# A change to a kernel

A Trainium2 kernel in Tile for eight cores. Each change is traced through the code before it is run; then its result is given, and at the end why.

## The inputs

From the reference program:

~~~python
kernel_name = 'mk_decoder_postln_d1_seqx_r8_9d1c9c'
~~~

The reference program's inputs, by name, type and shape, before any split over the cores:

~~~text
x: bfloat16 [4, 256, 512]
ctx_4096: bfloat16 [4, 1601, 512]
mask_1x1xSxS2_ff0: bfloat16 [1, 1, 256, 1601]
L0_attn_w_gate: bfloat16 [1376, 512]
L0_attn_w_up: bfloat16 [1376, 512]
L0_attn_w_down: bfloat16 [512, 1376]
L0_xattn_Wq: bfloat16 [4096, 512]
L0_xattn_Wk: bfloat16 [1024, 512]
L0_xattn_Wv: bfloat16 [1024, 512]
L0_xattn_Wo: bfloat16 [512, 4096]
L0_xattn_q_norm_w: bfloat16 [128]
L0_xattn_k_norm_w: bfloat16 [128]
L0_ffn_route_w: bfloat16 [8, 512]
L0_ffn_A: bfloat16 [8, 16, 512]
L0_ffn_Bw: bfloat16 [8, 512, 16]
~~~

## The kernel

This version passes the check below.

~~~python
from contextlib import ExitStack
from concourse import mybir
import concourse.bass as bass
from concourse.masks import make_identity
from concourse.replica_groups import get_cc_xor_peer_info, get_dma_mask_from_physical
from concourse.libnrt import logical_to_physical_core_id, PhysicalAddress
AF = mybir.ActivationFunctionType
ALU = mybir.AluOpType
BF = mybir.dt.bfloat16
F32 = mybir.dt.float32
CORES = [list(range(8))]
I = 1376
KEEP = I - I // 2
NKT = 13
NK = 1601
EPS = 1e-5
VW = 130
def input_shard_spec():
    pair = ("core_a", "core_b")
    return {
        "x": (pair, "hbm", None),
        "ctx_4096": (pair, None, None),
        "L0_xattn_Wq": ("hbm", None),
        "L0_xattn_Wk": ("hbm", None),
        "L0_xattn_Wv": ("hbm", None),
        "L0_xattn_Wo": (None, "hbm"),
    }
def kernel(tc, ins, outs):
    nc = tc.nc
    ET = mybir.EngineType
    with ExitStack() as es:
        sb = es.enter_context(tc.tile_pool(name="sb", bufs=1))
        wk2 = es.enter_context(tc.tile_pool(name="wk2", bufs=2))
        psS = es.enter_context(tc.tile_pool(name="psS", bufs=3, space=bass.MemoryType.PSUM))
        psO = es.enter_context(tc.tile_pool(name="psO", bufs=2, space=bass.MemoryType.PSUM))
        psM = es.enter_context(tc.tile_pool(name="psM", bufs=3, space=bass.MemoryType.PSUM))
        hbm = nc.sync.partition_id() % 2
        es.enter_context(tc.manual_schedule(engines={ET.PE, ET.Activation, ET.DVE, ET.Pool, ET.SP}))
        x_nat = sb.tile([128, 512], BF, name="x_nat")
        xT = sb.tile([128, 4, 128], BF, name="xT")
        wgT = sb.tile([128, 4, I], BF, name="wgT", tag="big0")
        wuT = sb.tile([128, 4, I], BF, name="wuT", tag="big1")
        wdT = sb.tile([128, 11, 512], BF, name="wdT", tag="wdwo")
        wkT = sb.tile([128, 4, 512], BF, name="wkT")
        wvT = sb.tile([128, 4, 512], BF, name="wvT")
        cT = sb.tile([128, 4, 1664], BF, name="cT")
        wqT = sb.tile([128, 4, 2048], BF, name="wqT")
        aT = sb.tile([128, 4, 128], BF, name="aT")
        rw_nat = sb.tile([8, 512], BF, name="rw_nat")
        bw_nat = sb.tile([128, 4, 8, 16], BF, name="bw_nat")
        qw = sb.tile([128, 1], BF, name="qw")
        kw = sb.tile([128, 1], BF, name="kw")
        mk_nat = sb.tile([128, 2, NK], BF, name="mk_nat", tag="mo")
        em_nat = sb.tile([128, 2, NKT * 128], BF, name="em_nat")
        emT = sb.tile([128, 2, NKT, 128], BF, name="emT")
        ld = nc.sync
        ctx = ins["ctx_4096"]
        wd = ins["L0_attn_w_down"]
        wq = ins["L0_xattn_Wq"]
        msk = ins["mask_1x1xSxS2_ff0"][0, 0]
        quarters = [(0, 352), (352, 704), (704, 1040), (1040, I)]
        kchunks = [(0, 512), (512, 1024), (1024, 1536), (1536, 1664)]
        ld.dma_start_transpose(out=wkT[:], in_=ins["L0_xattn_Wk"][:, :])
        ld.dma_start_transpose(out=cT[:, :, 0:512], in_=ctx[0, 0:512, :])
        ld.dma_start_transpose(out=xT[:], in_=ins["x"][0])
        for c0, c1 in quarters:
            ld.dma_start_transpose(out=wgT[:, :, c0:c1], in_=ins["L0_attn_w_gate"][c0:c1])
        ld.dma_start_transpose(out=cT[:, :, 512:1024], in_=ctx[0, 512:1024, :])
        ld.dma_start_transpose(out=wuT[:], in_=ins["L0_attn_w_up"][:, :])
        ld.dma_start_transpose(out=cT[:, :, 1024:1536], in_=ctx[0, 1024:1536, :])
        ld.dma_start_transpose(out=cT[:, :, 1536:1664], in_=ctx[0, NK - 128:NK, :])
        ld.dma_start_transpose(out=wvT[:], in_=ins["L0_xattn_Wv"][:, :])
        ld.dma_start(out=mk_nat[:, 0, :], in_=msk[bass.ds(hbm * 128, 128), :])
        ld.dma_start(out=mk_nat[:, 1, :], in_=msk[bass.ds(128 - hbm * 128, 128), :])
        ld.dma_start_transpose(out=wdT[:, 0:10, :], in_=wd[:, 0:1280])
        ld.dma_start_transpose(out=wdT[:, 10:11, :], in_=wd[:, I - 128:I])
        ld.dma_start(out=x_nat[:], in_=ins["x"][0])
        ld.dma_start_transpose(out=wqT[:, :, 0:1024], in_=wq[0:1024])
        ld.dma_start(out=qw[:], in_=ins["L0_xattn_q_norm_w"].rearrange("(p o) -> p o", o=1))
        ld.dma_start(out=kw[:], in_=ins["L0_xattn_k_norm_w"].rearrange("(p o) -> p o", o=1))
        ident = sb.tile([128, 128], BF, name="ident")
        make_identity(nc, ident[:])
        ones = sb.tile([128, 1], BF, name="ones")
        nc.gpsimd.memset(ones[:], 1.0)
        epsb = sb.tile([128, 1], F32, name="epsb")
        nc.gpsimd.memset(epsb[:], EPS)
        iota8 = sb.tile([128, 8], F32, name="iota8")
        for j in range(8):
            nc.gpsimd.memset(iota8[:, j:j + 1], float(j))
        NR = 10
        pw = sb.tile([128, NR + 2], F32, name="pw")
        for r in range(NR + 2):
            nc.gpsimd.memset(pw[:, r:r + 1], 2.0 ** (-r) / I)
        vaug = sb.tile([128, NKT, 4, VW], BF, name="vaug")
        nc.gpsimd.memset(vaug[:, :, :, 128:129], 1.0)
        nc.gpsimd.memset(em_nat[:, :, 1536:1599], 0.0)
        kT = [sb.tile([128, 1664], BF, name=f"kT{g}") for g in range(4)]
        rk = sb.tile([128, 4, NKT], F32, name="rk")
        pend = []
        ssp = psO.tile([128, 512], F32, name="op", tag="o")
        def kgroup(g, c):
            c0, c1 = kchunks[c]
            kp = psS.tile([128, 512], F32, name="kp", tag="s")
            for k in range(4):
                nc.tensor.matmul(kp[:, 0:c1 - c0], lhsT=wkT[:, k, g * 128:(g + 1) * 128], rhs=cT[:, k, c0:c1], start=(k == 0), stop=(k == 3))
            nc.scalar.copy(out=kT[g][:, c0:c1], in_=kp[:, 0:c1 - c0])
        def ksq(g, c):
            c0, c1 = kchunks[c]
            sq = wk2.tile([128, 512], BF, name="sq", bufs=4)
            nc.gpsimd.tensor_tensor(out=sq[:, 0:c1 - c0], in0=kT[g][:, c0:c1], in1=kT[g][:, c0:c1], op=ALU.mult)
            pend.append((g, c, sq))
        def ssgroup():
            g, c, sq = pend.pop(0)
            c0, c1 = kchunks[c]
            for i in range((c1 - c0) // 128):
                kt = c0 // 128 + i
                nc.tensor.matmul(ssp[:, g * NKT + kt:g * NKT + kt + 1], lhsT=sq[:, i * 128:(i + 1) * 128], rhs=ones[:], start=True, stop=True)
        def vgroup(kt, eng):
            vp = psS.tile([128, 512], F32, name="vp", tag="s")
            for k in range(4):
                nc.tensor.matmul(vp[:], lhsT=cT[:, k, kt * 128:(kt + 1) * 128], rhs=wvT[:, k, :], start=(k == 0), stop=(k == 3))
            eng(out=vaug[:, kt, :, 0:128], in_=vp[:].rearrange("p (g d) -> p g d", g=4))
        nc.scalar.preload_act_table(AF.Silu)
        for g in range(4):
            kgroup(g, 0)
            ksq(g, 0)
        s = sb.tile([128, I], F32, name="s")
        a = sb.tile([128, I], F32, name="a")
        ab = sb.tile([128, I], BF, name="ab", tag="ab")
        asum = sb.tile([128, 5], F32, name="asum")
        for ci, (c0, c1) in enumerate(quarters):
            hp = psM.tile([128, 512], F32, name="hp", tag="m")
            for k in range(4):
                nc.tensor.matmul(hp[:, 0:c1 - c0], lhsT=xT[:, k, :], rhs=wgT[:, k, c0:c1], start=(k == 0), stop=(k == 3))
            nc.scalar.activation(s[:, c0:c1], hp[:, 0:c1 - c0], AF.Silu)
            nc.scalar.activation(a[:, c0:c1], s[:, c0:c1], AF.Abs, accum_out=asum[:, ci:ci + 1])
            nc.vector.tensor_copy(out=ab[:, c0:c1], in_=a[:, c0:c1])
        nc.scalar.preload_act_table_set("natural_log_exp_and_others")
        u = sb.tile([128, I], F32, name="u", tag="u")
        su = sb.tile([128, I], F32, name="su")
        nc.vector.reduce_sum(out=asum[:, 4:5], in_=asum[:, 0:4], axis=mybir.AxisListType.X)
        dl = sb.tile([128, NR + 2], F32, name="dl")
        nc.vector.tensor_scalar(out=dl[:], in0=pw[:], scalar1=asum[:, 4:5], scalar2=None, op0=ALU.mult)
        thr = sb.tile([128, NR + 2], F32, name="thr")
        cnt = sb.tile([128, NR + 2], F32, name="cnt")
        sg = sb.tile([128, NR + 2], F32, name="sg")
        junk = sb.tile([128, I], BF, name="junk")
        for r in range(NR):
            cur = dl[:, 0:1] if r == 0 else thr[:, r:r + 1]
            nc.vector.tensor_scalar(out=junk[:], in0=ab[:], scalar1=cur, scalar2=0.0, op0=ALU.is_gt, op1=ALU.add, accum_out=cnt[:, r:r + 1])
            nc.vector.tensor_scalar(out=sg[:, r:r + 1], in0=cnt[:, r:r + 1], scalar1=KEEP + 0.5, scalar2=-0.5, op0=ALU.is_gt, op1=ALU.add)
            nc.vector.scalar_tensor_tensor(out=thr[:, r + 1:r + 2], in0=sg[:, r:r + 1], scalar=dl[:, r:r + 1], in1=cur, op0=ALU.mult, op1=ALU.add)
        hi = sb.tile([128, 2], F32, name="hi")
        nc.vector.scalar_tensor_tensor(out=hi[:, 0:1], in0=thr[:, NR:NR + 1], scalar=1.0 + 1.01 * 2.0 ** -8, in1=dl[:, NR:NR + 1], op0=ALU.mult, op1=ALU.add)
        nc.vector.tensor_scalar(out=hi[:, 1:2], in0=hi[:, 0:1], scalar1=-1.0, scalar2=None, op0=ALU.mult)
        def ugroup(ci):
            c0, c1 = [(0, 512), (512, 1024), (1024, I)][ci]
            up = psM.tile([128, 512], F32, name="up", tag="m")
            for k in range(4):
                nc.tensor.matmul(up[:, 0:c1 - c0], lhsT=xT[:, k, :], rhs=wuT[:, k, c0:c1], start=(k == 0), stop=(k == 3))
            nc.scalar.copy(out=u[:, c0:c1], in_=up[:, 0:c1 - c0])
            nc.gpsimd.tensor_tensor(out=su[:, c0:c1], in0=s[:, c0:c1], in1=u[:, c0:c1], op=ALU.mult)
        for g in range(4):
            kgroup(g, 1)
            ksq(g, 1)
            ssgroup()
        for ci in range(3):
            ugroup(ci)
            ssgroup()
        for g in range(4):
            kgroup(g, 2)
            ksq(g, 2)
            if g < 1:
                ssgroup()
        for g in range(4):
            kgroup(g, 3)
            ksq(g, 3)
        def mask_factor(t, h):
            if h == 0:
                nc.scalar.activation(em_nat[:, t, 0:768], mk_nat[:, t, 0:768], AF.Exp)
            else:
                nc.scalar.activation(em_nat[:, t, 768:1536], mk_nat[:, t, 768:1536], AF.Exp)
                nc.scalar.activation(em_nat[:, t, 1599:1664], mk_nat[:, t, 1536:NK], AF.Exp)
                ld.dma_start_transpose(out=emT[:, t], in_=em_nat[:, t, :])
        for i in range(4):
            vgroup(i, nc.scalar.copy)
            mask_factor(i // 2, i % 2)
        signs = sb.tile([128, I], BF, name="signs")
        nc.scalar.activation(signs[:], a[:], AF.Sign, bias=hi[:, 1:2], accum_out=cnt[:, NR:NR + 1])
        for kt in range(4, 7):
            vgroup(kt, nc.scalar.copy)
            ssgroup()
            ssgroup()
        ld.dma_start_transpose(out=wqT[:, :, 1024:2048], in_=wq[1024:2048])
        ld.dma_start_transpose(out=aT[:], in_=ins["L0_ffn_A"].rearrange("e r d -> (e r) d"))
        ld.dma_start(out=rw_nat[:], in_=ins["L0_ffn_route_w"][:, :])
        for c in range(4):
            ld.dma_start(out=bw_nat[:, c], in_=ins["L0_ffn_Bw"][:, c * 128:(c + 1) * 128, :].rearrange("e p r -> p e r"))
        low = sb.tile([128, I], F32, name="low", tag="big0")
        nc.vector.scalar_tensor_tensor(out=low[:], in0=a[:], scalar=hi[:, 0:1], in1=a[:], op0=ALU.is_le, op1=ALU.mult)
        m8 = sb.tile([128, 16], F32, name="m8")
        nc.vector.max(out=m8[:, 0:8], in_=low[:])
        nidx = sb.tile([128, 1], F32, name="nidx")
        nc.vector.tensor_scalar(out=nidx[:], in0=cnt[:, NR:NR + 1], scalar1=-0.5, scalar2=float(KEEP - I // 2), op0=ALU.mult, op1=ALU.add)
        nc.vector.tensor_scalar(out=nidx[:], in0=nidx[:], scalar1=0.0, scalar2=7.0, op0=ALU.max, op1=ALU.min)
        nc.vector.scalar_tensor_tensor(out=m8[:, 8:16], in0=iota8[:], scalar=nidx[:], in1=m8[:, 0:8], op0=ALU.is_ge, op1=ALU.mult)
        tst = sb.tile([128, 1], F32, name="tst")
        nc.vector.reduce_max(out=tst[:], in_=m8[:, 8:16], axis=mybir.AxisListType.X)
        gu = sb.tile([128, I], BF, name="gu", tag="ab")
        nc.vector.scalar_tensor_tensor(out=gu[:, 0:768], in0=a[:, 0:768], scalar=tst[:], in1=su[:, 0:768], op0=ALU.is_gt, op1=ALU.mult)
        nc.vector.scalar_tensor_tensor(out=gu[:, 768:I], in0=a[:, 768:I], scalar=tst[:], in1=su[:, 768:I], op0=ALU.is_gt, op1=ALU.mult)
        nc.vector.memset(wdT[0:32, 10, :], 0.0)
        guT = sb.tile([128, 11, 128], BF, name="guT")
        for lo_, hi_ in ((0, 6), (6, 11)):
            tp = psM.tile([128, 8, 128], BF, name="tp", tag="m")
            for i in range(lo_, hi_):
                c0 = i * 128 if i < 10 else I - 128
                nc.tensor.transpose(tp[:, i - lo_, :], gu[:, c0:c0 + 128], ident[:])
            nc.scalar.copy(out=guT[:, lo_:hi_, :], in_=tp[:, 0:hi_ - lo_, :])
            vgroup(7 if lo_ == 0 else 8, nc.vector.tensor_copy)
        yp = psM.tile([128, 512], F32, name="yp", tag="m")
        for i in range(11):
            nc.tensor.matmul(yp[:], lhsT=guT[:, i, :], rhs=wdT[:, i, :], start=(i == 0), stop=(i == 10))
        woT = sb.tile([128, 16, 512], BF, name="woT", tag="wdwo")
        ld.dma_start_transpose(out=woT[:], in_=ins["L0_xattn_Wo"][:, :])
        def layernorm(src, dst, nm, fill=()):
            st = sb.tile([128, 6], F32, name=nm + "st")
            mv = sb.tile([128, 4], F32, name=nm + "mv")
            nc.vector.bn_stats(out=st[:], in_=src)
            nc.vector.bn_aggr(out=mv[:, 0:2], in_=st[:])
            nc.scalar.activation(mv[:, 2:3], mv[:, 1:2], AF.Ln, bias=epsb[:])
            nc.scalar.activation(mv[:, 3:4], mv[:, 2:3], AF.Exp, scale=-0.5)
            for d in dst:
                nc.vector.tensor_scalar(out=d, in0=src, scalar1=mv[:, 0:1], scalar2=mv[:, 3:4], op0=ALU.subtract, op1=ALU.mult)
        r1 = sb.tile([128, 512], F32, name="r1", tag="r")
        nc.vector.tensor_tensor(out=r1[:], in0=yp[:], in1=x_nat[:], op=ALU.add)
        x1 = sb.tile([128, 512], F32, name="x1")
        x1b = sb.tile([128, 512], BF, name="x1b")
        layernorm(r1[:], (x1b[:], x1[:]), "ln1")
        vgroup(9, nc.scalar.copy)
        vgroup(10, nc.scalar.copy)
        x1T = [sb.tile([128, 4, 128], BF, name=f"x1T{t}") for t in range(2)]
        tp = psM.tile([128, 8, 128], BF, name="tp", tag="m")
        for k in range(4):
            nc.tensor.transpose(tp[:, k, :], x1b[:, k * 128:(k + 1) * 128], ident[:])
        nc.scalar.copy(out=x1T[0][:], in_=tp[:, 0:4, :])
        while pend:
            ssgroup()
        lnk = sb.tile([128, 4, NKT], F32, name="lnk")
        def rk_all():
            nc.scalar.activation(lnk[:].rearrange("p g k -> p (g k)"), ssp[:, 0:4 * NKT], AF.Ln, scale=1.0 / 128, bias=epsb[:])
            nc.scalar.activation(rk[:].rearrange("p g k -> p (g k)"), lnk[:].rearrange("p g k -> p (g k)"), AF.Exp, scale=-0.5)
        wqk = sb.tile([128, 1], F32, name="wqk")
        nc.vector.scalar_tensor_tensor(out=wqk[:], in0=qw[:], scalar=128.0 ** -0.5, in1=kw[:], op0=ALU.mult, op1=ALU.mult)
        qT = {}
        oT = sb.tile([128, 2, 16, 128], BF, name="oT", tag="mo")
        units = [(0, 0), (0, 1), (1, 0), (1, 1), (1, 2), (1, 3), (0, 2), (0, 3)]
        class QProj:
            def __init__(self, t, g):
                self.t, self.g = t, g
            def mm(self):
                self.qp = psM.tile([128, 512], F32, name="qp", tag="m")
                for k in range(4):
                    nc.tensor.matmul(self.qp[:], lhsT=x1T[self.t][:, k, :], rhs=wqT[:, k, self.g * 512:(self.g + 1) * 512], start=(k == 0), stop=(k == 3))
            def sq(self, eng=None):
                self.qe = wk2.tile([128, 4, 128], BF, name="qe")
                nc.vector.tensor_copy(out=self.qe[:].rearrange("p j d -> p (j d)"), in_=self.qp[:])
                self.qj = wk2.tile([128, 4, 128], BF, name="qj")
                (eng or nc.gpsimd).tensor_tensor(out=self.qj[:], in0=self.qe[:], in1=self.qe[:], op=ALU.mult)
            def first(self):
                self.qe = self.qp[:].rearrange("p (j d) -> p j d", j=4)
                self.ssq = wk2.tile([128, 12], F32, name="ssq")
                qj = wk2.tile([128, 128], F32, name="qjf", bufs=1)
                for j in range(4):
                    nc.scalar.activation(qj[:], self.qe[:, j, :], AF.Square, accum_out=self.ssq[:, j:j + 1])
            def red(self):
                self.ssq = wk2.tile([128, 12], F32, name="ssq")
                nc.vector.reduce_sum(out=self.ssq[:, 0:4], in_=self.qj[:], axis=mybir.AxisListType.X)
            def rs(self):
                nc.scalar.activation(self.ssq[:, 4:8], self.ssq[:, 0:4], AF.Ln, scale=1.0 / 128, bias=epsb[:])
                nc.scalar.activation(self.ssq[:, 8:12], self.ssq[:, 4:8], AF.Exp, scale=-0.5)
            def nrm(self):
                self.qs = wk2.tile([128, 4, 128], BF, name="qs")
                nc.vector.tensor_tensor(out=self.qs[:], in0=self.qe[:] if hasattr(self, "qj") else self.qe, in1=self.ssq[:, 8:12].unsqueeze(2).to_broadcast([128, 4, 128]), op=ALU.mult)
            def tr(self):
                self.tq = psM.tile([128, 8, 128], BF, name="tq", tag="m")
                for j in range(4):
                    nc.tensor.transpose(self.tq[:, j, :], self.qs[:, j, :], ident[:])
            def ev(self):
                q = sb.tile([128, 512], BF, name=f"qT{self.t}{self.g}")
                nc.vector.tensor_scalar(out=q[:], in0=self.tq[:, 0:4, :].rearrange("p j d -> p (j d)"), scalar1=wqk[:], scalar2=None, op0=ALU.mult)
                qT[self.t, self.g] = q
        class PV:
            def __init__(self, t, g, P):
                self.t, self.g, self.P, self.i = t, g, P, 0
                self.op = [None, None]
            def mm(self, n):
                for _ in range(n):
                    if self.i == 52:
                        return
                    j, kt = divmod(self.i, NKT)
                    if self.i % 26 == 0:
                        self.op[j // 2] = psO.tile([128, 512], F32, name="op", tag="o")
                    nc.tensor.matmul(self.op[j // 2][:, (j % 2) * 129:(j % 2) * 129 + 129], lhsT=self.P[:, kt, j * 128:(j + 1) * 128], rhs=vaug[:, kt, self.g, 0:129], start=(kt == 0), stop=(kt == NKT - 1))
                    self.i += 1
            def nrm(self, h):
                if h == 0:
                    self.on = wk2.tile([128, 4, 128], BF, name="on")
                ov = self.op[h][:, 0:258].rearrange("p (b d) -> p b d", b=2)
                rd = wk2.tile([128, 2, 1], F32, name="rd")
                nc.vector.reciprocal(out=rd[:], in_=ov[:, :, 128:129])
                nc.vector.tensor_tensor(out=self.on[:, 2 * h:2 * h + 2, :], in0=ov[:, :, 0:128], in1=rd[:].to_broadcast([128, 2, 128]), op=ALU.mult)
            def tr(self):
                self.tq = psM.tile([128, 8, 128], BF, name="tq", tag="m")
                for j in range(4):
                    nc.tensor.transpose(self.tq[:, j, :], self.on[:, j, :], ident[:])
            def ev(self):
                nc.vector.tensor_copy(out=oT[:, self.t, self.g * 4:(self.g + 1) * 4, :], in_=self.tq[:, 0:4, :])
        def qk(t, g, kt, P):
            sp = psS.tile([128, 512], F32, name="sp", tag="s")
            nc.tensor.matmul(sp[:], lhsT=kT[g][:, kt * 128:(kt + 1) * 128], rhs=qT[t, g][:], start=True, stop=True)
            nc.scalar.activation(P[:, kt], sp[:], AF.Exp, scale=rk[:, g, kt:kt + 1])
        def em(t, kt, P):
            pv = P[:, kt].rearrange("p (j q) -> p j q", j=4)
            nc.vector.tensor_tensor(out=pv, in0=pv, in1=emT[:, t, kt].unsqueeze(1).to_broadcast([128, 4, 128]), op=ALU.mult)
        arT = sb.tile([128, 4, 136], BF, name="arT")
        bwT = sb.tile([128, 4, 128], BF, name="bwT")
        def prep_ar():
            nc.vector.tensor_copy(out=arT[:, :, 0:128], in_=aT[:])
            tp = psM.tile([128, 8, 128], BF, name="tp", tag="m")
            for k in range(4):
                nc.tensor.transpose(tp[:, k, 0:8], rw_nat[:, k * 128:(k + 1) * 128], ident[0:8, 0:8])
            nc.vector.tensor_copy(out=arT[:, :, 128:136], in_=tp[:, 0:4, 0:8])
        onesq = sb.tile([128, 128], BF, name="onesq")
        nc.gpsimd.memset(onesq[:], 1.0)
        cs = sb.tile([128, 136], F32, name="cs")
        def prep_cs():
            cp = psM.tile([128, 512], F32, name="cp", tag="m")
            for k in range(4):
                nc.tensor.matmul(cp[:, 0:136], lhsT=onesq[:], rhs=arT[:, k, :], start=(k == 0), stop=(k == 3))
            nc.vector.tensor_copy(out=cs[:], in_=cp[:, 0:136])
        def prep_bw():
            tp = psM.tile([128, 8, 128], BF, name="tp", tag="m")
            for c in range(4):
                nc.tensor.transpose(tp[:, c, :], bw_nat[:, c].rearrange("p e r -> p (e r)"), ident[:])
            nc.vector.tensor_copy(out=bwT[:], in_=tp[:, 0:4, :])
        q = QProj(*units[0])
        q.mm()
        q.first()
        q.rs()
        vgroup(11, nc.scalar.copy)
        q.nrm()
        rk_all()
        q.tr()
        q.ev()
        vgroup(12, nc.vector.tensor_copy)
        part = sb.tile([128, 512], F32, name="part")
        gat = cT[:].rearrange("p a b -> p (a b)")[:, 0:4096].rearrange("p (r d) -> p r d", r=8)
        cc = es.enter_context(tc.collective(replica_groups=CORES, shared_outs=[x1T[1][:], part[:], gat], sems=3))
        def to_partner(dst, src, sem):
            for arm in tc.SwitchCoreId([mybir.EngineType.Pool], n=512):
                p = get_cc_xor_peer_info(arm.logical, 1, node_id_4=arm.node_id_4)
                cc.remote_dma(dst, src, remote_sem=sem, pid=p.peer_pid, routing_id=p.peer_routing_id, dma_engine_mask=p.peer_dma_mask)
            cc.wait_inc(sem, 16, acquire=[dst])
        to_partner(x1T[1][:], x1T[0][:], cc.sems[0])
        mine = sb.tile([128, 512], F32, name="mine")
        xo = [None, None]
        def wo(t, g, first, last):
            if first:
                xo[t] = psM.tile([128, 512], F32, name="xo", tag="m")
            for j in range(4):
                nc.tensor.matmul(xo[t][:], lhsT=oT[:, t, g * 4 + j, :], rhs=woT[:, g * 4 + j, :], start=(first and j == 0), stop=(last and j == 3))
        pv = pvp = None
        for n, (t, g) in enumerate(units):
            P = sb.tile([128, NKT, 512], BF, name="P", tag=f"big{n % 2}")
            nq = QProj(*units[n + 1]) if n + 1 < len(units) else None
            at = {}
            if pvp:
                at.setdefault(1, []).append(lambda pvp=pvp: pvp.nrm(1))
                at.setdefault(4, []).append(pvp.tr)
                at.setdefault(4, []).append(pvp.ev)
            if nq and n == 0:
                for st_, f in ((0, nq.mm), (1, lambda: nq.sq(nc.vector)), (2, nq.red), (5, nq.rs), (6, nq.nrm), (9, nq.tr), (9, nq.ev)):
                    at.setdefault(st_, []).append(f)
            elif nq:
                for st_, f in ((0, nq.mm), (1, nq.sq), (4, nq.red), (6, nq.rs), (7, nq.nrm), (10, nq.tr), (10, nq.ev)):
                    at.setdefault(st_, []).append(f)
            if pv:
                at.setdefault(8, []).append(lambda pv=pv: pv.nrm(0))
            if n == 0:
                at.setdefault(4, []).append(prep_ar)
                at.setdefault(7, []).append(prep_bw)
                at.setdefault(10, []).append(prep_cs)
            for kt in range(NKT):
                qk(t, g, kt, P)
                if pv:
                    pv.mm(4)
                for f in at.get(kt, ()):
                    f()
                em(t, kt, P)
            pvp = pv
            pv = PV(t, g, P)
        pvp.nrm(1)
        pv.mm(26)
        pvp.tr()
        pvp.ev()
        pv.nrm(0)
        pv.mm(26)
        for gg in range(4):
            wo(1, gg, gg == 0, gg == 3)
        pv.nrm(1)
        nc.scalar.copy(out=mine[:], in_=xo[1][:])
        to_partner(part[:], mine[:], cc.sems[1])
        for gg in range(3):
            wo(0, gg, gg == 0, False)
        pv.tr()
        pv.ev()
        wo(0, 3, False, True)
        nc.vector.tensor_tensor(out=part[:], in0=part[:], in1=x1[:], op=ALU.add)
        halves = [(0, 256), (256, 512)]
        r2 = sb.tile([128, 512], F32, name="r2", tag="r")
        r2b = sb.tile([128, 512], BF, name="r2b")
        st2 = sb.tile([128, 2, 6], F32, name="st2")
        mv2 = sb.tile([128, 6], F32, name="mv2")
        x2T = sb.tile([128, 4, 128], BF, name="x2T")
        for h, (c0, c1) in enumerate(halves):
            nc.vector.tensor_tensor(out=r2[:, c0:c1], in0=xo[0][:, c0:c1], in1=part[:, c0:c1], op=ALU.add)
            nc.scalar.copy(out=r2b[:, c0:c1], in_=r2[:, c0:c1])
            tp = psM.tile([128, 8, 128], BF, name="tp", tag="m")
            for k in range(2):
                nc.tensor.transpose(tp[:, k, :], r2b[:, c0 + k * 128:c0 + (k + 1) * 128], ident[:])
            if h:
                for hh, (d0, d1) in enumerate(halves):
                    nc.vector.bn_stats(out=st2[:, hh, :], in_=r2[:, d0:d1])
                nc.vector.bn_aggr(out=mv2[:, 0:2], in_=st2[:])
                nc.vector.tensor_copy(out=x2T[:, 2:4, :], in_=tp[:, 0:2, :])
            else:
                nc.scalar.copy(out=x2T[:, 0:2, :], in_=tp[:, 0:2, :])
        nc.scalar.activation(mv2[:, 2:3], mv2[:, 1:2], AF.Ln, bias=epsb[:])
        nc.scalar.activation(mv2[:, 3:4], mv2[:, 2:3], AF.Exp, scale=-0.5)
        nc.scalar.activation(mv2[:, 4:5], mv2[:, 2:3], AF.Exp, scale=-1.0)
        nc.vector.tensor_scalar(out=mv2[:, 5:6], in0=mv2[:, 0:1], scalar1=-1.0, scalar2=None, op0=ALU.mult)
        fp = psM.tile([128, 512], F32, name="fp", tag="m")
        for k in range(4):
            nc.tensor.matmul(fp[:, 0:136], lhsT=x2T[:, k, :], rhs=arT[:, k, :], start=(k == 0), stop=(k == 3))
        fpn = sb.tile([128, 136], F32, name="fpn")
        nc.vector.scalar_tensor_tensor(out=fpn[:], in0=cs[:], scalar=mv2[:, 5:6], in1=fp[:, 0:136], op0=ALU.mult, op1=ALU.add)
        lmax = sb.tile([128, 2], F32, name="lmax")
        nc.vector.reduce_max(out=lmax[:, 0:1], in_=fpn[:, 128:136], axis=mybir.AxisListType.X)
        nc.vector.tensor_scalar(out=lmax[:, 1:2], in0=lmax[:, 0:1], scalar1=mv2[:, 4:5], scalar2=None, op0=ALU.mult)
        lg = sb.tile([128, 8], F32, name="lg")
        nc.vector.tensor_scalar(out=lg[:], in0=fpn[:, 128:136], scalar1=lmax[:, 0:1], scalar2=lmax[:, 1:2], op0=ALU.is_equal, op1=ALU.mult)
        wh = sb.tile([128, 8, 16], BF, name="wh")
        nc.vector.tensor_tensor(out=wh[:], in0=fpn[:, 0:128].rearrange("p (e r) -> p e r", e=8), in1=lg[:].unsqueeze(2).to_broadcast([128, 8, 16]), op=ALU.mult)
        x2 = sb.tile([128, 512], F32, name="x2")
        nc.vector.tensor_scalar(out=x2[:], in0=r2[:], scalar1=mv2[:, 0:1], scalar2=mv2[:, 3:4], op0=ALU.subtract, op1=ALU.mult)
        tp = psM.tile([128, 8, 128], BF, name="tp", tag="m")
        nc.tensor.transpose(tp[:, 0, :], wh[:].rearrange("p e r -> p (e r)"), ident[:])
        whT = sb.tile([128, 128], BF, name="whT")
        nc.scalar.copy(out=whT[:], in_=tp[:, 0, :])
        zp = psM.tile([128, 512], F32, name="zp", tag="m")
        r3 = sb.tile([128, 512], F32, name="r3", tag="r")
        st3 = sb.tile([128, 2, 6], F32, name="st3")
        mv3 = sb.tile([128, 4], F32, name="mv3")
        for h, (c0, c1) in enumerate(halves):
            nc.tensor.matmul(zp[:, c0:c1], lhsT=whT[:], rhs=bwT[:].rearrange("p c o -> p (c o)")[:, c0:c1], start=True, stop=True)
            nc.vector.tensor_tensor(out=r3[:, c0:c1], in0=zp[:, c0:c1], in1=x2[:, c0:c1], op=ALU.add)
            nc.vector.bn_stats(out=st3[:, h, :], in_=r3[:, c0:c1])
        nc.vector.bn_aggr(out=mv3[:, 0:2], in_=st3[:])
        nc.scalar.activation(mv3[:, 2:3], mv3[:, 1:2], AF.Ln, bias=epsb[:])
        nc.scalar.activation(mv3[:, 3:4], mv3[:, 2:3], AF.Exp, scale=-0.5)
        fin = sb.tile([128, 512], BF, name="fin")
        nc.vector.tensor_scalar(out=fin[:], in0=r3[:], scalar1=mv3[:, 0:1], scalar2=mv3[:, 3:4], op0=ALU.subtract, op1=ALU.mult)
        for arm in tc.SwitchCoreId([mybir.EngineType.Pool], n=512):
            r = arm.logical % 8
            me = logical_to_physical_core_id(arm.logical, arm.node_id_4)
            tg = logical_to_physical_core_id(arm.logical - r, arm.node_id_4)
            pa = PhysicalAddress.from_phys(tg)
            legal = get_dma_mask_from_physical(me, tg)
            mask = 0
            for e in range(16):
                if legal >> e & 1 and bin(mask).count("1") < 8:
                    mask |= 1 << e
            assert bin(mask).count("1") == 8
            cc.remote_dma(gat[:, r, :], fin[:], remote_sem=cc.sems[2], pid=pa.pnc, routing_id=pa.rid, dma_engine_mask=mask)
            if r == 0:
                cc.wait_inc(cc.sems[2], 64, acquire=[gat])
        nc.sync.dma_start(out=outs[0].rearrange("b (h p) d -> p (b h) d", p=128), in_=gat)
~~~

## The check

Each version is built for the chip and then run in the instruction-level simulator with its race detector on. The run must end, and the outputs must be finite and agree with the reference within bounds. A version can fail by a data race, a semaphore race, a deadlock, NaN or inf, wrong values, a read of memory that it has not written, or a refusal by the build. The simulator fills memory that was never written with NaN and refuses most reads of bytes that still belong to an earlier tile. Tile gives a tile its slot at its first write; tiles of one tag take their slots in the order in which the code first writes them, while other ready work may be reordered; a deadlock over slots is found when the kernel is built.

## Change 1, to the kernel above

~~~diff
--- before.py
+++ after.py
@@ -51,7 +51,8 @@
         qw = sb.tile([128, 1], BF, name="qw")
         kw = sb.tile([128, 1], BF, name="kw")
         mk_nat = sb.tile([128, 2, NK], BF, name="mk_nat", tag="mo")
-        em_nat = sb.tile([128, 2, NKT * 128], BF, name="em_nat")
+        em_all = sb.tile([128, 4096], BF, name="em_all")
+        em_nat = em_all[:, 0:2 * NKT * 128].rearrange("p (t k) -> p t k", t=2)
         emT = sb.tile([128, 2, NKT, 128], BF, name="emT")
         ld = nc.sync
         ctx = ins["ctx_4096"]
@@ -59,9 +60,12 @@
         wq = ins["L0_xattn_Wq"]
         msk = ins["mask_1x1xSxS2_ff0"][0, 0]
         quarters = [(0, 352), (352, 704), (704, 1040), (1040, I)]
-        kchunks = [(0, 512), (512, 1024), (1024, 1536), (1536, 1664)]
-        ld.dma_start_transpose(out=wkT[:], in_=ins["L0_xattn_Wk"][:, :])
-        ld.dma_start_transpose(out=cT[:, :, 0:512], in_=ctx[0, 0:512, :])
+        kchunks = [(0, 256), (256, 512), (512, 1024), (1024, 1536), (1536, 1664)]
+        wk = ins["L0_xattn_Wk"]
+        ld.dma_start_transpose(out=wkT[:, :, 0:128], in_=wk[0:128])
+        ld.dma_start_transpose(out=cT[:, :, 0:256], in_=ctx[0, 0:256, :])
+        ld.dma_start_transpose(out=wkT[:, :, 128:512], in_=wk[128:512])
+        ld.dma_start_transpose(out=cT[:, :, 256:512], in_=ctx[0, 256:512, :])
         ld.dma_start_transpose(out=xT[:], in_=ins["x"][0])
         for c0, c1 in quarters:
             ld.dma_start_transpose(out=wgT[:, :, c0:c1], in_=ins["L0_attn_w_gate"][c0:c1])
@@ -78,6 +82,8 @@
         ld.dma_start_transpose(out=wqT[:, :, 0:1024], in_=wq[0:1024])
         ld.dma_start(out=qw[:], in_=ins["L0_xattn_q_norm_w"].rearrange("(p o) -> p o", o=1))
         ld.dma_start(out=kw[:], in_=ins["L0_xattn_k_norm_w"].rearrange("(p o) -> p o", o=1))
+        warm = sb.tile([128, 512], BF, name="warm", tag="r")
+        nc.vector.memset(warm[:], 0.0)
         ident = sb.tile([128, 128], BF, name="ident")
         make_identity(nc, ident[:])
         ones = sb.tile([128, 1], BF, name="ones")
@@ -94,6 +100,7 @@
         vaug = sb.tile([128, NKT, 4, VW], BF, name="vaug")
         nc.gpsimd.memset(vaug[:, :, :, 128:129], 1.0)
         nc.gpsimd.memset(em_nat[:, :, 1536:1599], 0.0)
+        nc.gpsimd.memset(em_all[:, 2 * NKT * 128:4096], 0.0)
         kT = [sb.tile([128, 1664], BF, name=f"kT{g}") for g in range(4)]
         rk = sb.tile([128, 4, NKT], F32, name="rk")
         pend = []
@@ -120,6 +127,9 @@
             for k in range(4):
                 nc.tensor.matmul(vp[:], lhsT=cT[:, k, kt * 128:(kt + 1) * 128], rhs=wvT[:, k, :], start=(k == 0), stop=(k == 3))
             eng(out=vaug[:, kt, :, 0:128], in_=vp[:].rearrange("p (g d) -> p g d", g=4))
+        for _ in range(9):
+            wp = psS.tile([128, 512], F32, name="wp", tag="s")
+            nc.tensor.matmul(wp[:], lhsT=warm[:, 0:128], rhs=warm[:], start=True, stop=True)
         nc.scalar.preload_act_table(AF.Silu)
         for g in range(4):
             kgroup(g, 0)
@@ -129,6 +139,10 @@
         ab = sb.tile([128, I], BF, name="ab", tag="ab")
         asum = sb.tile([128, 5], F32, name="asum")
         for ci, (c0, c1) in enumerate(quarters):
+            if ci % 2 == 0:
+                for g in (ci, ci + 1):
+                    kgroup(g, 1)
+                    ksq(g, 1)
             hp = psM.tile([128, 512], F32, name="hp", tag="m")
             for k in range(4):
                 nc.tensor.matmul(hp[:, 0:c1 - c0], lhsT=xT[:, k, :], rhs=wgT[:, k, c0:c1], start=(k == 0), stop=(k == 3))
@@ -161,20 +175,22 @@
             nc.scalar.copy(out=u[:, c0:c1], in_=up[:, 0:c1 - c0])
             nc.gpsimd.tensor_tensor(out=su[:, c0:c1], in0=s[:, c0:c1], in1=u[:, c0:c1], op=ALU.mult)
         for g in range(4):
-            kgroup(g, 1)
-            ksq(g, 1)
+            kgroup(g, 2)
+            ksq(g, 2)
             ssgroup()
         for ci in range(3):
             ugroup(ci)
             ssgroup()
         for g in range(4):
-            kgroup(g, 2)
-            ksq(g, 2)
-            if g < 1:
-                ssgroup()
+            kgroup(g, 3)
+            ssgroup()
         for g in range(4):
-            kgroup(g, 3)
             ksq(g, 3)
+        signs = sb.tile([128, I], BF, name="signs", tag="jk")
+        nc.scalar.activation(signs[:], a[:], AF.Sign, bias=hi[:, 1:2], accum_out=cnt[:, NR:NR + 1])
+        for g in range(4):
+            kgroup(g, 4)
+            ksq(g, 4)
         def mask_factor(t, h):
             if h == 0:
                 nc.scalar.activation(em_nat[:, t, 0:768], mk_nat[:, t, 0:768], AF.Exp)
@@ -182,14 +198,8 @@
                 nc.scalar.activation(em_nat[:, t, 768:1536], mk_nat[:, t, 768:1536], AF.Exp)
                 nc.scalar.activation(em_nat[:, t, 1599:1664], mk_nat[:, t, 1536:NK], AF.Exp)
                 ld.dma_start_transpose(out=emT[:, t], in_=em_nat[:, t, :])
-        for i in range(4):
-            vgroup(i, nc.scalar.copy)
-            mask_factor(i // 2, i % 2)
-        signs = sb.tile([128, I], BF, name="signs")
-        nc.scalar.activation(signs[:], a[:], AF.Sign, bias=hi[:, 1:2], accum_out=cnt[:, NR:NR + 1])
-        for kt in range(4, 7):
+        for kt in range(2):
             vgroup(kt, nc.scalar.copy)
-            ssgroup()
             ssgroup()
         ld.dma_start_transpose(out=wqT[:, :, 1024:2048], in_=wq[1024:2048])
         ld.dma_start_transpose(out=aT[:], in_=ins["L0_ffn_A"].rearrange("e r d -> (e r) d"))
@@ -210,17 +220,18 @@
         nc.vector.scalar_tensor_tensor(out=gu[:, 0:768], in0=a[:, 0:768], scalar=tst[:], in1=su[:, 0:768], op0=ALU.is_gt, op1=ALU.mult)
         nc.vector.scalar_tensor_tensor(out=gu[:, 768:I], in0=a[:, 768:I], scalar=tst[:], in1=su[:, 768:I], op0=ALU.is_gt, op1=ALU.mult)
         nc.vector.memset(wdT[0:32, 10, :], 0.0)
-        guT = sb.tile([128, 11, 128], BF, name="guT")
+        guT = sb.tile([128, 11, 128], BF, name="guT", tag="jk")
         for lo_, hi_ in ((0, 6), (6, 11)):
             tp = psM.tile([128, 8, 128], BF, name="tp", tag="m")
             for i in range(lo_, hi_):
                 c0 = i * 128 if i < 10 else I - 128
                 nc.tensor.transpose(tp[:, i - lo_, :], gu[:, c0:c0 + 128], ident[:])
             nc.scalar.copy(out=guT[:, lo_:hi_, :], in_=tp[:, 0:hi_ - lo_, :])
-            vgroup(7 if lo_ == 0 else 8, nc.vector.tensor_copy)
         yp = psM.tile([128, 512], F32, name="yp", tag="m")
         for i in range(11):
             nc.tensor.matmul(yp[:], lhsT=guT[:, i, :], rhs=wdT[:, i, :], start=(i == 0), stop=(i == 10))
+        for i in range(4):
+            mask_factor(i // 2, i % 2)
         woT = sb.tile([128, 16, 512], BF, name="woT", tag="wdwo")
         ld.dma_start_transpose(out=woT[:], in_=ins["L0_xattn_Wo"][:, :])
         def layernorm(src, dst, nm, fill=()):
@@ -230,26 +241,29 @@
             nc.vector.bn_aggr(out=mv[:, 0:2], in_=st[:])
             nc.scalar.activation(mv[:, 2:3], mv[:, 1:2], AF.Ln, bias=epsb[:])
             nc.scalar.activation(mv[:, 3:4], mv[:, 2:3], AF.Exp, scale=-0.5)
-            for d in dst:
-                nc.vector.tensor_scalar(out=d, in0=src, scalar1=mv[:, 0:1], scalar2=mv[:, 3:4], op0=ALU.subtract, op1=ALU.mult)
+            for i, d in enumerate(dst):
+                nc.vector.tensor_scalar(out=d, in0=src[:, i * 256:(i + 1) * 256], scalar1=mv[:, 0:1], scalar2=mv[:, 3:4], op0=ALU.subtract, op1=ALU.mult)
+            return mv
         r1 = sb.tile([128, 512], F32, name="r1", tag="r")
         nc.vector.tensor_tensor(out=r1[:], in0=yp[:], in1=x_nat[:], op=ALU.add)
         x1 = sb.tile([128, 512], F32, name="x1")
         x1b = sb.tile([128, 512], BF, name="x1b")
-        layernorm(r1[:], (x1b[:], x1[:]), "ln1")
-        vgroup(9, nc.scalar.copy)
-        vgroup(10, nc.scalar.copy)
+        mv1 = layernorm(r1[:], (x1b[:, 0:256], x1b[:, 256:512]), "ln1")
+        vgroup(2, nc.vector.tensor_copy)
+        vgroup(3, nc.vector.tensor_copy)
         x1T = [sb.tile([128, 4, 128], BF, name=f"x1T{t}") for t in range(2)]
-        tp = psM.tile([128, 8, 128], BF, name="tp", tag="m")
-        for k in range(4):
-            nc.tensor.transpose(tp[:, k, :], x1b[:, k * 128:(k + 1) * 128], ident[:])
-        nc.scalar.copy(out=x1T[0][:], in_=tp[:, 0:4, :])
+        for h in range(2):
+            tp = psM.tile([128, 8, 128], BF, name="tp", tag="m")
+            for k in range(2):
+                nc.tensor.transpose(tp[:, k, :], x1b[:, (2 * h + k) * 128:(2 * h + k + 1) * 128], ident[:])
+            nc.scalar.copy(out=x1T[0][:, 2 * h:2 * h + 2, :], in_=tp[:, 0:2, :])
         while pend:
             ssgroup()
         lnk = sb.tile([128, 4, NKT], F32, name="lnk")
         def rk_all():
             nc.scalar.activation(lnk[:].rearrange("p g k -> p (g k)"), ssp[:, 0:4 * NKT], AF.Ln, scale=1.0 / 128, bias=epsb[:])
             nc.scalar.activation(rk[:].rearrange("p g k -> p (g k)"), lnk[:].rearrange("p g k -> p (g k)"), AF.Exp, scale=-0.5)
+        nc.vector.tensor_scalar(out=x1[:], in0=r1[:], scalar1=mv1[:, 0:1], scalar2=mv1[:, 3:4], op0=ALU.subtract, op1=ALU.mult)
         wqk = sb.tile([128, 1], F32, name="wqk")
         nc.vector.scalar_tensor_tensor(out=wqk[:], in0=qw[:], scalar=128.0 ** -0.5, in1=kw[:], op0=ALU.mult, op1=ALU.mult)
         qT = {}
@@ -268,11 +282,25 @@
                 self.qj = wk2.tile([128, 4, 128], BF, name="qj")
                 (eng or nc.gpsimd).tensor_tensor(out=self.qj[:], in0=self.qe[:], in1=self.qe[:], op=ALU.mult)
             def first(self):
-                self.qe = self.qp[:].rearrange("p (j d) -> p j d", j=4)
+                self.qp = psM.tile([128, 512], F32, name="qp", tag="m")
+                qe = self.qp[:].rearrange("p (j d) -> p j d", j=4)
                 self.ssq = wk2.tile([128, 12], F32, name="ssq")
                 qj = wk2.tile([128, 128], F32, name="qjf", bufs=1)
                 for j in range(4):
-                    nc.scalar.activation(qj[:], self.qe[:, j, :], AF.Square, accum_out=self.ssq[:, j:j + 1])
+                    for k in range(4):
+                        nc.tensor.matmul(qe[:, j, :], lhsT=x1T[self.t][:, k, :], rhs=wqT[:, k, (self.g * 4 + j) * 128:(self.g * 4 + j + 1) * 128], start=(k == 0), stop=(k == 3))
+                    nc.scalar.activation(qj[:], qe[:, j, :], AF.Square, accum_out=self.ssq[:, j:j + 1])
+                self.rs()
+                self.qs = wk2.tile([128, 4, 128], BF, name="qs")
+                q = sb.tile([128, 512], BF, name=f"qT{self.t}{self.g}")
+                for h in range(2):
+                    hs = slice(2 * h, 2 * h + 2)
+                    nc.vector.tensor_tensor(out=self.qs[:, hs], in0=qe[:, hs], in1=self.ssq[:, 8 + 2 * h:10 + 2 * h].unsqueeze(2).to_broadcast([128, 2, 128]), op=ALU.mult)
+                    tq = psM.tile([128, 8, 128], BF, name="tq", tag="m")
+                    for j in range(2):
+                        nc.tensor.transpose(tq[:, j, :], self.qs[:, 2 * h + j, :], ident[:])
+                    nc.vector.tensor_scalar(out=q[:, h * 256:(h + 1) * 256], in0=tq[:, 0:2, :].rearrange("p j d -> p (j d)"), scalar1=wqk[:], scalar2=None, op0=ALU.mult)
+                qT[self.t, self.g] = q
             def red(self):
                 self.ssq = wk2.tile([128, 12], F32, name="ssq")
                 nc.vector.reduce_sum(out=self.ssq[:, 0:4], in_=self.qj[:], axis=mybir.AxisListType.X)
@@ -281,7 +309,7 @@
                 nc.scalar.activation(self.ssq[:, 8:12], self.ssq[:, 4:8], AF.Exp, scale=-0.5)
             def nrm(self):
                 self.qs = wk2.tile([128, 4, 128], BF, name="qs")
-                nc.vector.tensor_tensor(out=self.qs[:], in0=self.qe[:] if hasattr(self, "qj") else self.qe, in1=self.ssq[:, 8:12].unsqueeze(2).to_broadcast([128, 4, 128]), op=ALU.mult)
+                nc.vector.tensor_tensor(out=self.qs[:], in0=self.qe[:], in1=self.ssq[:, 8:12].unsqueeze(2).to_broadcast([128, 4, 128]), op=ALU.mult)
             def tr(self):
                 self.tq = psM.tile([128, 8, 128], BF, name="tq", tag="m")
                 for j in range(4):
@@ -345,17 +373,10 @@
                 nc.tensor.transpose(tp[:, c, :], bw_nat[:, c].rearrange("p e r -> p (e r)"), ident[:])
             nc.vector.tensor_copy(out=bwT[:], in_=tp[:, 0:4, :])
         q = QProj(*units[0])
-        q.mm()
         q.first()
-        q.rs()
-        vgroup(11, nc.scalar.copy)
-        q.nrm()
         rk_all()
-        q.tr()
-        q.ev()
-        vgroup(12, nc.vector.tensor_copy)
         part = sb.tile([128, 512], F32, name="part")
-        gat = cT[:].rearrange("p a b -> p (a b)")[:, 0:4096].rearrange("p (r d) -> p r d", r=8)
+        gat = em_all[:].rearrange("p (r d) -> p r d", r=8)
         cc = es.enter_context(tc.collective(replica_groups=CORES, shared_outs=[x1T[1][:], part[:], gat], sems=3))
         def to_partner(dst, src, sem):
             for arm in tc.SwitchCoreId([mybir.EngineType.Pool], n=512):
@@ -395,6 +416,8 @@
                 qk(t, g, kt, P)
                 if pv:
                     pv.mm(4)
+                elif kt >= 2 and kt - 2 < 9:
+                    vgroup(kt + 2, nc.vector.tensor_copy if kt % 2 else nc.scalar.copy)
                 for f in at.get(kt, ()):
                     f()
                 em(t, kt, P)
~~~

### Trace

1. Hunks in order.
 - `em_nat` becomes a view of the first 3328 columns of a new tile `em_all` [128, 4096] BF.
 - `kchunks` grows to five chunks. The `wkT` and first `cT` transposes are split.
 - `warm` is added, tag "r", with a DVE memset.
 - Pool memsets the tail `em_all[:, 3328:4096]`.
 - Nine `wp` matmuls are added on psS tag "s".
 - `kgroup/ksq(g, 1)` move into the quarter loop. Later chunks are renumbered and the `ssgroup` calls redistributed.
 - `signs` moves earlier and shares tag "jk" with `guT`.
 - `mask_factor` moves behind `yp`. `vgroup` 0..12 are spread out, the last nine into unit 0.
 - `layernorm` writes two halves and returns `mv`; `x1` is written later. `x1T[0]` is filled in halves.
 - `QProj.first` absorbs mm, rs, nrm, tr and ev. `nrm` loses its branch.
 - `gat` moves from `cT` to `em_all`.

2. Loads. `wk[0:128]` gives [128, 4, 128] in `wkT[:, :, 0:128]`, and `wk[128:512]` gives the other 384 columns. `cT` gets 0:256 and 256:512. Together they cover what the two old DMAs covered, all still on `ld`, with row counts in multiples of 16. `kgroup(0, 0)` reads `wkT[:, k, 0:128]` and `cT[:, k, 0:256]`, both written by then. `wk` shadows nothing; the pool is `wk2`.

3. Chunk indices. For (0,256), `ssgroup` runs i = 0..1 with kt 0 and 1; (256,512) gives kt 2 and 3; (512,1024) gives 4..7; (1024,1536) gives 8..11; (1536,1664) gives 12. Every column g*13+kt of `ssp` is written once. Each write has start=True, which clears written-bits in the bank but not data, and nothing accumulates there, so earlier columns survive.

4. Does `pend` ever run empty? Pushes: 4 (c=0), 4 (c=1), 4 (c=2). Pops: one in each g trip of c=2, making 4, then 3 with `ugroup`, leaving 5. The c=3 loop pops 4, leaving 1. `ksq(g,3)` and `ksq(g,4)` push 8, making 9. The two-trip `vgroup` loop keeps one `ssgroup()` and pops 2, leaving 7 for `while pend`. It never underflows, and 20 are popped in all.

5. Can the four `sq` slots lock? Number the squares 1..20; square n+4 needs pop n. Pool order is squares 1..12, su0..su2, then 13..20. PE order is all c=0 and c=1 groups and all `hp`, then pops 1..4 among c=2, `ugroup`s with pops 5..7, pops 8..11 among c=3, the c=4 groups, pops 12 and 13 with `vgroup`, then 14..20 after the `x1b` transposes.
 Square 5 blocks Pool until pop 1. Before pop 1 PE needs only ACT evictions of `kp` and `hp`, and those read nothing that blocked Pool would produce.
 Square 9 waits for pop 5, behind ugroup 0's matmuls, whose psM slots ACT frees. Square 12 waits for pop 8, which reads square 8, written after pop 4. Then Pool does su.
 Pop 12 needs square 12; pop 13 needs square 13, which needs pop 9 and su2.
 Square 18 waits for pop 14, behind `yp`, ln1 and the transposes. Those need su and `ident`, both earlier on Pool. Pops 18..20 need squares freed by pops 14..16. No cycle.

6. Warm-up. `warm` is fully memset on DVE, then read by PE. It occupies "r" before `r1`, in code order, and 1024 B fits in `r1`'s 2048. `wp` is never read; its three psS slots rotate among PE writes. The values are zero, so no NaN enters. The check at `r1` holds: its first write waits for the matmuls that read `warm`.

7. `signs` and `guT` under "jk". `signs` is 2752 B and `guT` 2816 B, one slot. `signs` is written by the Sign activation before `guT`'s first copy and read by nobody; only `accum_out=cnt[:, NR:NR + 1]` is used. Sign waits for `hi`, which DVE forms from `ab`, `asum` and `pw`, and no DVE step there waits for a later ACT instruction. The c=4 copies sit behind it on ACT and PE merely waits. Space changes by +1536 for `em_all` and −2752 for the sharing, a net shrink.

8. `em_nat` as a view. `em_all[:, 0:3328].rearrange("p (t k) -> p t k", t=2)` makes 1664 per t. Columns 0:1536 come from two Exps, 1536:1599 from the memset, 1599:1664 from the third Exp (65 columns, NK − 1536 = 65). The transpose reads all 1664, all written. Indexing `em_nat[:, t, 0:768]` is legal on an AP.
 Moving `mask_factor` behind `yp` puts the two `emT` DMAs on SP after `wqT`, `aT`, `rw_nat` and `bw_nat`, and before `woT`; none of them produces something the Exps need. `mk_nat` (tag "mo") is read before `oT` is first written.

9. `layernorm` halves. i=0 reads `src[:, 0:256]`, i=1 reads 256:512, into matching `x1b` slices. `x1` later reads `r1`, `mv1[:, 0:1]` and `mv1[:, 3:4]`, still held by their tiles; `r2` takes "r" only much later, and x1's reader is the add into `part` near the end. `x1T[0]`: h=0 fills blocks 0 and 1, h=1 fills 2 and 3, from transposes at columns (2h+k)*128. All four are filled.

10. `first`. `qp` holds four j groups in one bank, each 4 matmuls run to completion before the next start=True; the PSUM rules of the Trainium skill say such a start clears bits, not data, so finished blocks stay. Question: does ACT reading block j collide with PE writing block j+1 in the same bank? Tile orders any two engines on one bank within a tensor, so this serializes.
 `ssq[:, 8:10]` and `[:, 10:12]` scale the pairs; each tensor_tensor has one PSUM and one SBUF input. `qp` plus two `tq` need at most three psM slots, the number present, and preceding tiles are evicted by ACT or DVE reads already issued. `q` is filled 0:256 and 256:512 and registered in `qT[0, 0]`. `nrm`'s `self.qe[:]` is reached only by later units, all of which called `sq`. The removed `mm`, `rs`, `nrm`, `tr`, `ev` calls are all replaced inside `first`.

11. `vgroup` coverage. 0 and 1 come after the k groups, 2 and 3 after ln1, then unit 0 has `pv` None and kt = 2..10 gives `vgroup(4)`..`vgroup(12)`. All 13 are written before unit 1 issues `pv.mm(4)`. In unit 0 psS alternates `sp` and `vp`; ACT drains `sp`, and ACT or DVE drains `vp`, in queue order. DVE's preceding `em` waits for `emT` and the Exp only, never for a later PE instruction.

12. `gat` on `em_all`. Could a remote write hit `em_all` while `emT` still reads it? The reads are the two transposes, traced before `tc.collective(... shared_outs=[..., gat])`, and nothing local uses `em_all` until the final DMA. `cT`, now read by `vgroup(4..12)` after the collective's creation, is no longer shared, which is what makes that late placement safe. The collective's handshake itself is not printed. Moreover every core's `fin` reaches the root only after both partner exchanges and the whole attention, and the root's own long-finished use of `emT` precedes its final stage. On other cores the output DMA reads mask factors and the zeroed tail, all written; columns 3328:4096 have that memset. The eight slices of 512 fill 4096 exactly, and the count of 64 on `cc.sems[2]` is unchanged.

13. Weighing. The index ranges, slot counts and pops all agree, space falls, and each moved read has its writer ahead of it. The riskiest new access is the remote write into `em_all`; it closes on the `emT` transposes standing before the collective and on `vgroup` reading nothing of `em_all`. The next riskiest is Pool blocking on `sq`, closed by the pop order in step 5. The forecast is a pass; what remains is the unseen handshake.

Verdict before the run: it passes the check (chance of passing: 85 in 100).

### Result

The version passed the check.

## Why change 1 passed

A near version failed with a data race:

~~~text
concourse.bass_interp.WorkerRaceCondition: Worker process crashed during simulation: 1 (exit code 1)
Worker 1 raised bass_rust.RaceCondition: Multi-core race on cT_120: prior op issued by core 0, current op issued by core 7 (detected on core 0)
WRITE(cT_120) without proper synchronization with prior op READ(cT_120) which is core 0 PE instruction #481, but this WRITE is only synchronized with core 0 PE instructions through #414.
Prior Instruction I-4201 :  PE Ldweights in=[dt.bfloat16@cT_120_set+3840:[[6656, 128], [1, 128]]] tile_size=(128, 128) tile_position=(0, 0)  layer=timed_kernel
[cut]
~~~

From that version to this one (the hunks that bear on the fault; 3 others are left out):

~~~diff
--- before.py
+++ after.py
@@ -52,5 +52,6 @@
         kw = sb.tile([128, 1], BF, name="kw")
         mk_nat = sb.tile([128, 2, NK], BF, name="mk_nat", tag="mo")
-        em_nat = sb.tile([128, 2, NKT * 128], BF, name="em_nat")
+        em_all = sb.tile([128, 4096], BF, name="em_all")
+        em_nat = em_all[:, 0:2 * NKT * 128].rearrange("p (t k) -> p t k", t=2)
         emT = sb.tile([128, 2, NKT, 128], BF, name="emT")
         ld = nc.sync
@@ -100,4 +101,5 @@
         nc.gpsimd.memset(vaug[:, :, :, 128:129], 1.0)
         nc.gpsimd.memset(em_nat[:, :, 1536:1599], 0.0)
+        nc.gpsimd.memset(em_all[:, 2 * NKT * 128:4096], 0.0)
         kT = [sb.tile([128, 1664], BF, name=f"kT{g}") for g in range(4)]
         rk = sb.tile([128, 4, NKT], F32, name="rk")
@@ -375,5 +377,5 @@
         rk_all()
         part = sb.tile([128, 512], F32, name="part")
-        gat = cT[:].rearrange("p a b -> p (a b)")[:, 0:4096].rearrange("p (r d) -> p r d", r=8)
+        gat = em_all[:].rearrange("p (r d) -> p r d", r=8)
         cc = es.enter_context(tc.collective(replica_groups=CORES, shared_outs=[x1T[1][:], part[:], gat], sems=3))
         def to_partner(dst, src, sem):
~~~

The easiest place to break was the buffer that the other cores write. Change 1 moves nine value projections into unit 0 with `vgroup(kt + 2, ...)`, and each takes `cT[:, k, kt * 128:(kt + 1) * 128]` as `lhsT`. Those reads now come after `cc = es.enter_context(tc.collective(...))` in the code. In the near version `gat` was a view of `cT`, so the peers' sends of `fin` write into it. The message reports that write, issued by core 7, against a core 0 PE `Ldweights` of `cT_120` (#481), while the write is ordered with core 0's PE only through #414. Offset 3840 is 2 × 1664 + 512, so the read is that of `vgroup(4)` with `k` = 2, and it lies in core 7's slice `gat[:, 7, :]`, columns 3584:4096 of the flat view. It stands after the collective's creation and past #414, so nothing orders the write behind it. The `cc.wait_inc(cc.sems[2], 64, acquire=[gat])` does not help: it makes the root's own later accesses of `gat` wait for the count and holds back no peer's write.

`gat = em_all[:].rearrange("p (r d) -> p r d", r=8)` keeps it right. `em_all` is written by the memsets and the mask Exps and read by the two `emT` transposes, all before the collective; afterwards only the receives and the final DMA touch it. `em_all` is 4096 wide because 8 × 512 is needed and `em_nat` had 3328. The kernel before the change could share `cT` because all its `vgroup` calls, 11 and 12 included, preceded the collective.

On a chip. No chip run of this version is shown, and a pass in the simulator leaves that open.

The trace in hindsight. The forecast was right, and step 12 decided it: `em_all`'s local reads precede the collective, and `cT` is no longer shared.

Step 12 also says "every core's `fin` reaches the root only after both partner exchanges and the whole attention". That holds for the sender and its partner only; no printed line orders core 7 behind core 0's PE #481, and the message shows that such timing is no order.

Step 12's "On other cores the output DMA reads mask factors and the zeroed tail" is right: every send goes to core `arm.logical - r`, so cores 1 to 7 receive nothing in `gat`, and the memset of the tail matters for that read.

Step 12 left the handshake open as not printed; the passing run settles it for the simulator. The other counts recompute: 20 pushes and pops, 13 `vgroup` calls, +1536 and −2752 bytes.

To carry over. When local reads of a buffer move past the creation of a collective, check whether that buffer is in `shared_outs`: a peer's write was ordered here only with work up to some earlier point, so keep the local readers of a shared receive buffer's old contents before the collective; the readers of what the peers send stand behind `wait_inc` with `acquire=`.
